# A change to a kernel

A Trainium2 kernel in raw Bass. Each change is traced through the code before it is run; then its result is given, and at the end why.

## The inputs

From the reference program:

~~~python
kernel_name = 'mk_gnn_ffn_d2_gnn_r8_ac5d8b'
~~~

The reference program's inputs, by name, type and shape:

~~~text
x: float32 [1250, 1024]
src: int32 [41250]
dst: int32 [41250]
edge_weight: float32 [41250]
L0_gnn_bias: float32 [1024]
L0_ffn_wg: float32 [1024, 8]
L0_ffn_w1: float32 [8, 1024, 512]
L0_ffn_b1: float32 [8, 512]
L0_ffn_w2: float32 [8, 512, 1024]
L0_ffn_b2: float32 [8, 1024]
L1_gnn_W: float32 [1024, 1024]
L1_gnn_b: float32 [1024]
L1_ffn_w1: float32 [4096, 1024]
L1_ffn_w2: float32 [1024, 4096]
~~~

## The kernel

This version passes the check below. Parts that the changes do not touch are left out, as marked.

~~~python
from contextlib import ExitStack
import concourse.bass as bass
from concourse import mybir
F32 = mybir.dt.float32
F16 = mybir.dt.float16
F8 = mybir.dt.float8e4
I32 = mybir.dt.int32
U32 = mybir.dt.uint32
ALU = mybir.AluOpType
ACT = mybir.ActivationFunctionType
AX = mybir.AxisListType
P = 128
N = 1250
D = 1024
NT = (N + P - 1) // P
LAST = N - (NT - 1) * P
NP = NT * P
KD = D // P
E_EDGES = 41250
CH = (E_EDGES + P - 1) // P
CHP = 3 * P
WIN = 32
NW = NP // WIN
G = 10
RING = 5
NG_MAX = (CH + G - 1) // G
NE = 8
HID = 512
CAP = 2 * ((N + NE - 1) // NE)
SM = [P, P, CAP - 2 * P]
KH = HID // P
FH = 4096
KF = FH // P
SX = 1024.0
SW = 256.0
SH = 64.0
MAGIC = 12582912.0
LN_EPS = 1e-5
Q_EPS = 1e-5
class Steps:
    def __init__(self, eng, sem, base=0):
        self.eng, self.sem, self.base, self.n = eng, sem, base, 0
    def at(self, base):
        self.base, self.n = base, 0
    def inc(self, ins):
        ins.then_inc(self.sem, 1)
        self.n += 1
    def wait(self):
        self.eng.wait_ge(self.sem, self.base + self.n)
def build_kernel(nc, x_in, src_in, dst_in, ew_in, bias0_in, wg_in, w1_in, b1_in, w2_in, b2_in,
                 gw_in, gb_in, f1_in, f2_in, out):
    ctx = ExitStack()
    with ctx:
        OFF_X = (nc.sbuf_base + 31) // 32 * 32
        OFF_MISC = OFF_X + NT * D * 4
        OFF_LN = OFF_MISC + 14336
        OFF_AT = OFF_LN + 26624
        OFF_BIG = OFF_AT + 2 * NT * NP * 2
        END = nc.sbuf_usable_end
        cur = {"x": OFF_X, "misc": OFF_MISC, "ln": OFF_LN, "at": OFF_AT, "big": OFF_BIG}
        lim = {"x": OFF_MISC, "misc": OFF_LN, "ln": OFF_AT, "at": OFF_BIG, "big": END, "wide": END}
        def sb(area, name, shape, dt):
            n = 1
            for d in shape[1:]:
                n *= d
            size = (n * (2 if dt == F16 else 1 if dt == F8 else 4) + 31) // 32 * 32
            off = cur[area]
            cur[area] = off + size
            assert cur[area] <= lim[area], (area, name, cur[area] - lim[area])
            return nc.alloc_sbuf_tensor_at(name, shape, dt, offset=off)
        def restart(area, off):
            cur[area] = off
        def sem(name):
            return ctx.enter_context(nc.semaphore(name))
        x = sb("x", "x", [P, NT, D], F32)
        iota_r = sb("misc", "iota_r", [P, NP], F16)
# ... lines 77 to 89 left out
        rows_i = sb("misc", "rows_i", [1, 2, 48], I32)
# ... lines 91 to 109 left out
        st_wh = sb("ln", "st_wh", [P, 2, D], F32)
        st_wl = sb("ln", "st_wl", [P, 2, D], F32)
        restart("ln", OFF_LN)
        gx = sb("ln", "gx", [P, 2, 2 * D], F16)
        eo = sb("ln", "eo", [P, 2, D], F32)
        b2b = sb("ln", "b2b", [P, D], F32)
        ht32 = sb("ln", "ht32", [P, 2, CAP], F32)
        htl = sb("ln", "htl", [P, KH, CAP], F16)
        at_h = sb("at", "at_h", [P, NT, NP], F16)
        at_l = sb("at", "at_l", [P, NT, NP], F16)
        wt_h = sb("big", "wt_h", [P, NT, D], F16)
        wt_l = sb("big", "wt_l", [P, NT, D], F16)
        src_t = sb("big", "src_t", [P, CHP], F32)
        dst_t = sb("big", "dst_t", [P, CHP], F32)
        ewh_t = sb("big", "ewh_t", [P, CHP], F16)
        ewl_t = sb("big", "ewl_t", [P, CHP], F16)
        src_g = sb("big", "src_g", [P, 2, RING], F32)
        st_e = sb("big", "st_e", [P, 2, RING, 96], F16)
        big_mark = cur["big"]
        oh = sb("big", "oh", [P, RING, NP], F16)
        abs_in = sb("big", "abs_in", [P, 2, 2048], F32)
        restart("big", big_mark)
        nat_i = sb("big", "nat_i", [P, 2, 3, P], I32)
        nat_f = sb("big", "nat_f", [P, 2, 3, P], F32)
        nat_w = sb("big", "nat_w", [P, 3, P], F32)
        ew32_t = sb("big", "ew32_t", [P, CHP], F32)
        cm = sb("big", "cm", [P, 2, 3], F32)
        cmb = sb("big", "cmb", [P, 6, 48], F16)
        q_iota = sb("big", "q_iota", [48, CHP], F32)
        w_lo = sb("big", "w_lo", [48, 2], F32)
        ov = sb("big", "ov", [48, 2, CHP], F32)
        j_iota = sb("big", "j_iota", [48, 40], F32)
        kk = sb("big", "kk", [48, 8], F32)
        kk16 = sb("big", "kk16", [48, 2], F16)
        restart("big", OFF_BIG)
        wstage = sb("big", "wstage", [P, 4, 2048], F32)
        w1h = sb("big", "w1h", [P, KD, HID], F16)
        w1l = sb("big", "w1l", [P, KD, HID], F16)
        w2h = sb("big", "w2h", [P, KH, D], F16)
        w2l = sb("big", "w2l", [P, KH, D], F16)
        xdh = sb("big", "xdh", [P, KD, CAP], F16)
        xdl = sb("big", "xdl", [P, KD, CAP], F16)
        hth = sb("big", "hth", [P, KH, CAP], F16)
        restart("big", OFF_BIG + 32768)
        logits = sb("big", "logits", [P, NT, NE], F32)
        lmax = sb("big", "lmax", [P, NT, 8], F32)
        lidx = sb("big", "lidx", [P, NT, 8], U32)
        lidf = sb("big", "lidf", [P, NT, 8], F32)
        mask = sb("big", "mask", [P, 2, NT, NE], F16)
        tot_e = sb("big", "tot_e", [P, NE, 2 * NT], F32)
        scan_m = sb("big", "scan_m", [P, NE, 2 * NT], F32)
        scan_o = sb("big", "scan_o", [P, NE, 2 * NT], F32)
        loc3 = sb("big", "loc3", [P, 2 * NT, NE], F32)
        loc3b = sb("big", "loc3b", [P, 2 * NT, NE], F32)
        rt = sb("big", "rt", [P, 12, 2 * NT], F32)
        iota_lo = sb("big", "iota_lo", [P, P], F32)
        tok_f = sb("big", "tok_f", [P, 2 * NT], F32)
        oh_lo = sb("big", "oh_lo", [P, 2 * NT, P], F16)
        oh_hi = sb("big", "oh_hi", [P, 2 * NT, 3 * NE], F16)
        oh_hi2 = sb("big", "oh_hi2", [P, 2 * NT, 3 * NE], F16)
        valid_m = sb("big", "valid_m", [P, 2, NT, NE], F16)
        restart("big", OFF_BIG + 57344)
        back = sb("big", "back", [P, 4, D], F32)
        restart("big", OFF_BIG)
        gwt_h = sb("big", "gwt_h", [P, KD, D], F16)
        gwt_l = sb("big", "gwt_l", [P, KD, D], F16)
        hs_mark = cur["big"]
        hs_h = sb("big", "hs_h", [P, NT, D], F16)
        hs_l = sb("big", "hs_l", [P, NT, D], F16)
        h32 = sb("big", "h32", [P, D], F32)
        restart("big", hs_mark + 8192)
        gnat = sb("big", "gnat", [P, 2, D], F32)
        gnh = sb("big", "gnh", [P, 2, D], F16)
        gnl = sb("big", "gnl", [P, 2, D], F16)
# ... lines 184 to 199 left out
        ps = ctx.enter_context(nc.psum_tensor("ps", [P, 8, 512], F32))
        def bank16(b):
            return ps[:, b, :].bitcast(F16)
        xs_d = nc.dram_tensor("xs_d", [NP, 2 * D], F16).ap()
        eo_d = nc.dram_tensor("eo_d", [NE * CAP, D], F32).ap()
        s_pad = sem("s_pad")
        s_edges = sem("s_edges")
        s_x = sem("s_x")
        s_bias = sem("s_bias")
        s_b1 = sem("s_b1")
        s_wg = sem("s_wg")
        s_absin = [sem(f"s_absin{u}") for u in range(2)]
        s_const = sem("s_const")
        s_dv = sem("s_dv")
        s_natf = sem("s_natf")
        s_cmb = sem("s_cmb")
        s_et = sem("s_et")
        s_cmw = sem("s_cmw")
        s_kk = sem("s_kk")
        s_kr = sem("s_kr")
        s_rows = sem("s_rows")
        s_small = sem("s_small")
        s_group = sem("s_group")
        s_st = sem("s_st")
        s_oh = sem("s_oh")
        s_chunk = sem("s_chunk")
        s_win = sem("s_win")
        s_winread = sem("s_winread")
        s_stage = sem("s_stage")
        s_blk = sem("s_blk")
        s_built = sem("s_built")
        s_abs = sem("s_abs")
        s_bn = sem("s_bn")
        s_stat = sem("s_stat")
        s_pl = sem("s_pl")
        s_rstd = sem("s_rstd")
        s_biased = sem("s_biased")
        s_xn = sem("s_xn")
        s_xh = sem("s_xh")
        s_xl = sem("s_xl")
        s_th, s_tl = sem("s_th"), sem("s_tl")
        s_xth, s_xtl = sem("s_xth"), sem("s_xtl")
        s_mm = sem("s_mm")
        s_mmread = sem("s_mmread")
        s_xstore = [sem(f"s_xstore{u}") for u in range(2)]
# ... lines 245 to 293 left out
        s_hqt = sem("s_hqt")
# ... lines 295 to 300 left out
        R_GNN0, R_MOE, R_LIN1 = 0, NT, 2 * NT
        def last_of(i, n, k=1):
            return isinstance(i, int) and i >= n - k
        def hold(eng):
            eng.sem_inc(s_held, 1)
        def pairs(eng, body, n=NT):
            with eng.Fori(0, n // 2 - 1) as j:
                for u in range(2):
                    body(2 * j + u, u)
            for i in (n - 2, n - 1):
                body(i, i % 2)
        @block.sync
        def _(sp):
# ... lines 314 to 330 left out
            sp.dma_start(wg32[:, :, :], wg_in.rearrange("(k p) e -> p k e", p=P)).then_inc(s_wg, 16)
            sp.wait_ge(s_rows, 1)
            for m, w in enumerate((f1_in, f2_in)):
                pieces = w.rearrange("a b -> (a b)").rearrange("(n p c) -> n p c", p=P, c=2048)
# ... lines 335 to 340 left out
            def expert_piece(e, q):
                piece = w1v[e, q] if q < 2 else w2v[e, q - 2]
                sp.dma_start(wstage[:, q, :].rearrange("p (k h) -> p k h", k=4 if q < 2 else 2), piece).then_inc(s_wst[q], 16)
# ... lines 344 to 347 left out
            def store(i, u):
                sp.wait_ge(s_xh, R_MOE + i + 1)
                sp.dma_start(rows_d[i][:, 0:D], xh[:, u, :]).then_inc(s_xstore[u], 16)
                sp.wait_ge(s_xl, R_MOE + i + 1)
                sp.dma_start(rows_d[i][:, D:2 * D], xl[:, u, :]).then_inc(s_xstore[u], 16)
# ... lines 353 to 358 left out
            def expert(e, ep):
                if not last_of(e, NE):
                    for q in range(4):
                        sp.wait_ge(s_wl, 4 * e + q + 1)
                        expert_piece(e + 1, q)
                for s in range(3):
                    u = (ep + s) % 2
                    sp.wait_ge(s_g2r, 3 + 6 * e + 2 * s + 2)
                    sp.dma_start(expert_rows[e][s * P:s * P + SM[s], :], eo[0:SM[s], u, :]).then_inc(s_eout[u], 16)
                if not last_of(e, NE):
                    sp.dma_start(b2b[:, :], b2_in[e + 1].partition_broadcast(P)).then_inc(s_b2, 16)
# ... lines 370 to 372 left out
            def w1_rows(i, u):
                sp.wait_ge(s_gnl, i + 1)
                sp.dma_start(gnat[:, u, :], w1rows[i]).then_inc(s_gn[u], 16)
# ... lines 376 to 388 left out
            res = out[0:(NT - 1) * P, :].rearrange("(t p) d -> t p d", p=P)
            def result(i, u):
                sp.wait_ge(s_f2r, i + 1)
                if last_of(i, NT):
                    sp.dma_start(out[(NT - 1) * P:N, :], out_t[0:LAST, u, :]).then_inc(s_out[u], 16)
                else:
                    sp.dma_start(res[i], out_t[:, u, :]).then_inc(s_out[u], 16)
# ... lines 396 to 400 left out
        def _(pool):
# ... lines 402 to 408 left out
            g.memset(ones32[:, :], 1.0).then_inc(s_const, 1)
            g.iota(iota_r[:, :], [[1, NP]], base=0, channel_multiplier=0, **ok).then_inc(s_const, 1)
            g.iota(q_iota[:, :], [[1, CHP]], base=0, channel_multiplier=0, **ok).then_inc(s_const, 1)
            g.iota(j_iota[:, 0:NG_MAX], [[G, NG_MAX]], base=G, channel_multiplier=0, **ok).then_inc(s_const, 1)
            for k in range(2):
                g.iota(w_lo[:, k:k + 1], [[1, 1]], base=(WIN - 1) * k, channel_multiplier=WIN, **ok).then_inc(s_const, 1)
            pool.wait_ge(s_const, 13)
            g.affine_select(out=id16[:, :], in_=ones16[:, :], pattern=[[-1, P]], compare_op=ALU.is_equal,
                            fill=0.0, base=0, channel_multiplier=1).then_inc(s_const, 1)
            g.affine_select(out=id32[:, :], in_=ones32[:, :], pattern=[[-1, P]], compare_op=ALU.is_equal,
                            fill=0.0, base=0, channel_multiplier=1).then_inc(s_const, 1)
            g.affine_select(out=tri[:, :], in_=ones16[:, :], pattern=[[1, P]], compare_op=ALU.is_ge,
                            fill=0.0, base=0, channel_multiplier=-1).then_inc(s_const, 1)
            def rstd_tile(r, i, k):
                n = NT * r + i
                one = bass.ds(i, 1)
                pool.wait_ge(s_stat, n + 1)
                g.tensor_tensor(rtmp[:, 0:1], mv[:, one, 1], consts[:, 0:1], ALU.add).then_inc(s_pl, 1)
                pool.wait_ge(s_pl, 2 * n + 1)
                g.tensor_tensor(rtmp[:, 1:2], rtmp[:, 0:1], consts[:, 1:2], ALU.pow).then_inc(s_pl, 1)
                pool.wait_ge(s_pl, 2 * n + 2)
                g.tensor_tensor(rstd[:, one], rtmp[:, 1:2], consts[:, k:k + 1], ALU.mult).then_inc(s_rstd, 1)
            with pool.Fori(0, NT) as i:
                rstd_tile(0, i, 2)
            pool.wait_ge(s_bias, 16)
            with pool.Fori(0, NT) as i:
                pool.wait_ge(s_xn, R_GNN0 + i + 1)
                g.tensor_tensor(x[:, i, :], x[:, i, :], bias_b[:, :], ALU.add).then_inc(s_biased, 1)
            with pool.Fori(0, NT) as i:
                rstd_tile(1, i, 2)
            pool.wait_ge(s_mm, 1 + NT)
            g.iota(iota_lo[:, :], [[1, P]], base=0, channel_multiplier=0, **ok).then_inc(s_const, 1)
            g.iota(tok_f[:, :], [[0, 2], [P, NT]], base=0, channel_multiplier=1, **ok).then_inc(s_const, 1)
            g.memset(valid_m[:, :, :, :], 1.0).then_inc(s_const, 1)
            g.memset(scan_m[:, :, :], 1.0).then_inc(s_const, 1)
            pool.wait_ge(s_const, 20)
            for k in range(2):
                g.affine_select(out=valid_m[:, k, NT - 1, :], in_=valid_m[:, k, NT - 1, :],
                                pattern=[[0, NE]], compare_op=ALU.is_ge, fill=0.0, base=LAST - 1,
                                channel_multiplier=-1).then_inc(s_const, 1)
            g.memset(scan_m[:, :, 0:1], 0.0).then_inc(s_const, 1)
            pool.wait_ge(s_toki, 1)
            for u in range(2):
                pool.wait_ge(s_xstore[u], 16 * NT)
            for n in range(3 * NE):
                m = SM[n % 3]
                if n >= 2:
                    pool.wait_ge(s_gtl, n - 1)
                pool.indirect_dma_start(out=gx[0:m, n % 2, :], out_offset=None, in_=xs_d[:, :],
                                        in_offset=bass.IndirectOffsetOnAxis(ap=tok_i[0:m, n:n + 1], axis=0)
                                        ).then_inc(s_g[n % 2], 16)
            for u in range(2):
                pool.wait_ge(s_eout[u], 16 + 16 * 3 * NE // 2)
            for n in range(2 * NT):
                col = (n % 2) * NT + n // 2
                if n >= 4:
                    pool.wait_ge(s_mix, n - 3)
                pool.indirect_dma_start(out=back[:, n % 4, :], out_offset=None, in_=eo_d[:, :],
                                        in_offset=bass.IndirectOffsetOnAxis(ap=slot_i[:, col:col + 1], axis=0)
                                        ).then_inc(s_back[n % 4], 16)
            with pool.Fori(0, NT) as i:
                rstd_tile(2, i, 2)
            pool.wait_ge(s_degp, 1)
            g.tensor_tensor(dinv[:, 0, :], dinv[:, 1, :], consts[:, 1:2].to_broadcast([P, NT]), ALU.pow).then_inc(s_dinv, 1)
            with pool.Fori(0, NT) as i:
                rstd_tile(3, i, 3)
        @block.tensor
        def _(pe):
# ... lines 477 to 496 left out
            last.then_inc(s_kr, 1)
            pe.wait_ge(s_rows, 1)
            with pe.register("pe_chunks") as chunks:
                pe.reg_mov(chunks, 0)
                def window(w, u):
                    groups = pe.value_load(rows_i[0:1, 1, bass.ds(w, 1)], min_val=1, max_val=NG_MAX)
                    pe.wait_ge(s_winread, w + 1)
                    for r in range(3):
                        mm(ps[0:96, 3 * u + r, 0:2], zero16[:, :], zero16[:, 0:2], start=True, stop=False,
                           skip_group_check=True)
                    with pe.Fori(0, groups):
                        n = pe.snap(chunks, min_val=0, max_val=1 << 20)
                        for half in range(2):
                            pe.wait_ge(s_st, n + 5 * half + 5)
                            for c in range(RING):
                                pe.wait_ge(s_oh, n + 5 * half + c + 1)
                                for r in range(3):
                                    cols = slice(512 * r, min(512 * r + 512, NP))
                                    last = mm(ps[0:96, 3 * u + r, 0:cols.stop - cols.start], st_e[:, half, c, :],
                                              oh[:, c, cols], start=False, stop=False, skip_group_check=True)
                                last.then_inc(s_chunk, 1)
                        pe.reg_add(chunks, chunks, G)
                    for r in range(3):
                        last = mm(ps[0:96, 3 * u + r, 0:2], zero16[:, :], zero16[:, 0:2], start=False, stop=True,
                                  skip_group_check=True)
                    last.then_inc(s_win, 1)
# ... lines 523 to 541 left out
            def product(n, u, rh, rl):
                pe.wait_ge(s_xth, n + 1)
                pe.wait_ge(s_xtl, n + 1)
                pe.wait_ge(s_mmread, n + 1)
                for k in range(KD):
                    for a, (lhs, rhs) in enumerate(((xth, rh), (xth, rl), (xtl, rh))):
                        for h in range(2):
                            last = mm(ps[:, 2 * u + h, :], lhs[:, u, k, :], rhs[:, k, h * 512:(h + 1) * 512],
                                      start=(k == 0 and a == 0), stop=(k == KD - 1 and a == 2))
                last.then_inc(s_mm, 1)
            def normalised(r, body):
                transposes(r, 0)
                def step(i, u):
                    if not last_of(i, NT):
                        transposes(r + i + 1, 1 - u)
                    body(i, u)
                pairs(pe, step)
            pe.wait_ge(s_winread, 2 + NW)
            pe.wait_ge(s_built, 2 + NT)
            normalised(R_GNN0, lambda i, u: product(R_GNN0 + i, u, wt_h, wt_l))
            pe.wait_ge(s_small, 3)
            def logits_of(i, u):
                n = R_MOE + i
                pe.wait_ge(s_xth, n + 1)
                pe.wait_ge(s_xtl, n + 1)
                pe.wait_ge(s_mmread, n + 1)
                for k in range(KD):
                    for a, lhs in enumerate((xth, xtl)):
                        last = mm(ps[:, 6 + u, 0:2 * NE], lhs[:, u, k, :], wgs[:, k, :],
                                  start=(k == 0 and a == 0), stop=(k == KD - 1 and a == 1))
                last.then_inc(s_mm, 1)
# ... lines 573 to 582 left out
            def gathered(e, ep):
                for s in range(3):
                    m, n, u = SM[s], 3 * e + s, (ep + s) % 2
                    pe.wait_ge(s_g[u], 8 * n - 8 * u + 16)
                    for part, (b, read, done) in enumerate(((4, s_gch, s_gth), (5, s_gcl, s_gtl))):
                        pe.wait_ge(read, n + 1)
                        hold(pe)
                        for k in range(KD):
                            c = part * D + k * P
                            last = tr(bank16(b)[:, k * P:k * P + m], gx[0:m, u, c:c + P], id16[0:m, 0:m])
                        last.then_inc(done, 1)
# ... lines 594 to 620 left out
            def w1_t(i, u):
                pe.wait_ge(s_gnh, i + 1)
                pe.wait_ge(s_wth, i + 1)
                for k in range(KD):
                    tr(bank16(4)[:, k * P:(k + 1) * P], gnh[:, u, k * P:(k + 1) * P], id16[:, :])
                pe.wait_ge(s_gnl, 2 + i + 1)
                pe.wait_ge(s_wtl, i + 1)
                for k in range(KD):
                    last = tr(bank16(5)[:, k * P:(k + 1) * P], gnl[:, u, k * P:(k + 1) * P], id16[:, :])
                last.then_inc(s_wtp, 1)
# ... lines 631 to 678 left out
            def ffn_out(i):
                def hidden_t(q):
                    for k in range(KD):
                        last = tr(bank16(7 - q % 2)[:, k * P:(k + 1) * P], hq[:, (8 * q + k) * P:(8 * q + k + 1) * P], id16[:, :])
                    last.then_inc(s_hqt, 1)
                pe.wait_ge(s_hq, 2 + i + 1)
                hidden_t(0)
# ... lines 686 to 701 left out
            ffn_out(0)
            def ffn(i, u):
                ffn_in(i + 1, 1 - u)
                ffn_out(i)
# ... lines 706 to 710 left out
        def _(act):
# ... lines 712 to 718 left out
            act.sem_inc(s_ge, 4)
            def window(w, u, j, blk, ub):
                act.wait_ge(s_win, w + 1)
                act.wait_ge(s_built, blk + 1)
                rows = slice(WIN * j, WIN * j + WIN)
                pw = ps[:, 3 * u:3 * u + 3, :].rearrange("p b c -> p (b c)")
                cp(st_a[rows, ub, :], pw[0:32, 0:NP], ACT.Copy).then_inc(s_stage, 1)
                cp(st_wh[rows, ub, :], pw[32:64, 0:D], ACT.Copy).then_inc(s_stage, 1)
                cp(st_wl[rows, ub, :], pw[64:96, 0:D], ACT.Copy).then_inc(s_stage, 1)
                act.wait_ge(s_stage, 3 * w + 3)
                act.sem_inc(s_winread, 1)
            def abs_piece(n, u):
                act.wait_ge(s_absin[u], 8 * n - 8 * u + 16)
                cp(abs_in[:, u, :], abs_in[:, u, :], ACT.Abs, accum_out=abs_acc[:, bass.ds(n, 1)]).then_inc(s_abs, 1)
            window(0, 0, 0, 0, 0)
            with act.Fori(0, NW // 8 - 1) as bb:
# ... lines 735 to 739 left out
            def high(n, u):
                act.wait_ge(s_xn, n + 1)
                cp(xh[:, u, :], xn[:, u, :], ACT.Copy).then_inc(s_xh, 1)
            def copy_high(n, u):
                act.wait_ge(s_th, n + 1)
                cp(xth[:, u, :, :].rearrange("p k c -> p (k c)"), bank16(4), ACT.Copy).then_inc(s_xth, 1)
            def normalised(r, body, stored=False):
                high(r, 0)
                high(r + 1, 1)
                copy_high(r, 0)
                def step(i, u):
                    if not last_of(i, NT):
                        act.wait_ge(s_mm, r + i + 1)
                        copy_high(r + i + 1, 1 - u)
                    if not last_of(i, NT, 2):
                        act.wait_ge(s_tl, r + i + 1)
                        if stored:
                            act.wait_ge(s_xstore[u], 16 * i + 32 - 16 * u)
                        high(r + i + 2, u)
                    body(i, u)
                pairs(act, step)
            act.wait_ge(s_built, 2 + NT)
            normalised(R_GNN0, lambda i, u: None)
            act.wait_ge(s_tl, R_MOE)
# ... lines 764 to 768 left out
            def split_high(e, q):
                act.wait_ge(s_wst[q], 16 * e + 16)
                w = w1h[:, 4 * q:4 * q + 4, :] if q < 2 else w2h[:, 2 * q - 4:2 * q - 2, :]
                cp(w.rearrange("p k h -> p (k h)"), wstage[:, q, :], ACT.Copy, scale=SW).then_inc(s_wh, 1)
            def gathered(e):
                for s in range(3):
                    m = SM[s]
                    act.wait_ge(s_gth, 3 * e + s + 1)
                    cp(xdh[:, :, s * P:s * P + m], bank16(4).rearrange("p (k c) -> p k c", k=KD)[:, :, 0:m],
                       ACT.Copy).then_inc(s_gch, 1)
# ... lines 779 to 802 left out
            def w1_part(i, u):
                act.wait_ge(s_gn[u], 8 * i - 8 * u + 16)
                act.wait_ge(s_wtp, i + 1)
                cp(gnh[:, u, :], gnat[:, u, :], ACT.Copy, scale=SW).then_inc(s_gnh, 1)
                act.wait_ge(s_wtp, 1 + i + 1)
                cp(gwt_h[:, :, bass.ds(i * P, P)], bank16(4).rearrange("p (k c) -> p k c", k=KD), ACT.Copy).then_inc(s_wth, 1)
            pairs(act, w1_part, KD)
            def h_high(i, u):
                act.wait_ge(s_mmread, 2 + R_LIN1 + i + 1)
                flat = hs_h[:, :, :].rearrange("p t d -> p (t d)")
                cp(flat[:, bass.ds(i * D, D)], h32[:, :], ACT.Copy, scale=dinv[:, 1, bass.ds(i, 1)]).then_inc(s_hsh, 1)
            act.wait_ge(s_dinv2, 2)
            normalised(R_LIN1, h_high)
            act.wait_ge(s_sw, 2)
            with act.Fori(0, 16) as j:
                for u in range(4):
# ... lines 819 to 822 left out
                    cp(fy[:, u % 2, :], fnat[:, u, :], ACT.Identity, bias=sw[:, 6:7],
                       scale=fwinv[:, bass.ds(j, 1)]).then_inc(s_fy, 1)
            def ffn_in(i, u):
                act.wait_ge(s_xqt, i + 1)
                cp(xqt[:, u, :, :].rearrange("p k c -> p (k c)"), bank16(6), ACT.Copy).then_inc(s_xqc, 1)
                act.wait_ge(s_hq, i + 1)
                for n in range(8):
                    act.wait_ge(s_f1, 8 * i + n + 1)
                    cp(hf[:, u, n * 512:(n + 1) * 512], ps[:, n % 4, :], ACT.Gelu, scale=fs[:, u, 3:4]).then_inc(s_ge, 1)
            def ffn_out(i):
                for q in range(4):
                    act.wait_ge(s_hqt, 4 * i + q + 1)
                    cp(hqt[:, 8 * q:8 * q + 8, :].rearrange("p k c -> p (k c)"), bank16(7 - q % 2), ACT.Copy).then_inc(s_hqc, 1)
            act.wait_ge(s_fc, 2 + 64)
# ... lines 837 to 846 left out
        def _(dve):
            v = nc.vector
            steps = Steps(dve, s_dv)
            def do(ins):
                steps.inc(ins)
                steps.wait()
# ... lines 853 to 864 left out
            v.memset(nat_i[:, 0, 2, :], -1).then_inc(s_pad, 1)
            v.memset(nat_i[:, 1, 2, :], NP - 1).then_inc(s_pad, 1)
            v.memset(nat_w[:, 2, :], 0.0).then_inc(s_pad, 1)
            v.memset(sw[:, 6:7], MAGIC).then_inc(s_small, 1)
# ... lines 869 to 897 left out
            steps.inc(v.tensor_copy(kk16[:, 0:1], kk[:, 1:2]))
            v.tensor_scalar(kk16[:, 1:2], kk[:, 4:5], 1.0, None, ALU.add).then_inc(s_kk, 1)
            dve.wait_ge(s_kr, 1)
            v.tensor_copy(rows_i[:, :, :].rearrange("p a w -> p (a w)"), ps[0:1, 5, 0:96]).then_inc(s_rows, 1)
            dve.wait_ge(s_rows, 1)
            dve.wait_ge(s_b1, 16)
            v.tensor_scalar(b1c[:, :, :], b1c[:, :, :], SH, None, ALU.mult).then_inc(s_small, 1)
            dve.wait_ge(s_wg, 16)
            do(v.tensor_scalar(wg32[:, :, :], wg32[:, :, :], SW, None, ALU.mult))
            do(v.tensor_copy(wgs[:, :, 0:NE], wg32[:, :, :]))
            v.tensor_tensor(wgs[:, :, NE:2 * NE], wg32[:, :, :], wgs[:, :, 0:NE], ALU.subtract).then_inc(s_small, 1)
            def statistics(n, i):
                hold(dve)
                for h in range(2):
                    v.bn_stats(stats[:, h, :], x[:, i, h * 512:(h + 1) * 512]).then_inc(s_bn, 1)
                dve.wait_ge(s_bn, 3 * n + 2)
                hold(dve)
                v.bn_aggr(mv_one[:, :], stats[:, :, :]).then_inc(s_bn, 1)
                dve.wait_ge(s_bn, 3 * n + 3)
                v.tensor_copy(mv[:, i, :], mv_one[:, :]).then_inc(s_stat, 1)
            dve.wait_ge(s_x, 32)
            with dve.Fori(0, NT) as i:
                statistics(i, i)
            with dve.register("dve_chunks") as chunks, dve.register("dve_first") as first:
                dve.reg_mov(chunks, 0)
                def window(w):
                    dve.reg_load(first, rows_i[0:1, 0, bass.ds(w, 1)])
                    groups = dve.value_load(rows_i[0:1, 1, bass.ds(w, 1)], min_val=1, max_val=NG_MAX)
                    with dve.Fori(0, groups):
                        n = dve.snap(chunks, min_val=0, max_val=1 << 20)
                        at = dve.snap(first, min_val=0, max_val=CHP - G)
                        for half in range(2):
                            five = bass.ds(at + 5 * half, RING)
                            dve.wait_ge(s_chunk, n + 5 * half + 5)
                            v.tensor_copy(src_g[:, half, :], src_t[:, five])
                            st = st_e[:, half, :, :]
                            v.tensor_tensor(st[:, :, 0:WIN], iota_r[:, bass.ds(w * WIN, WIN)].unsqueeze(1).to_broadcast([P, RING, WIN]),
                                            dst_t[:, five].unsqueeze(2).to_broadcast([P, RING, WIN]),
                                            ALU.is_equal).then_inc(s_group, 5)
                            dve.wait_ge(s_group, n + 5 * half + 5)
                            v.tensor_tensor(st[:, :, WIN:2 * WIN], st[:, :, 0:WIN],
                                            ewh_t[:, five].unsqueeze(2).to_broadcast([P, RING, WIN]), ALU.mult)
                            v.tensor_tensor(st[:, :, 2 * WIN:3 * WIN], st[:, :, 0:WIN],
                                            ewl_t[:, five].unsqueeze(2).to_broadcast([P, RING, WIN]),
                                            ALU.mult).then_inc(s_st, 5)
                            for c in range(RING):
                                dve.wait_ge(s_chunk, n + 5 * half + c + 6)
                                v.tensor_scalar(oh[:, c, :], iota_r[:, 0:NP], src_g[:, half, c:c + 1], None,
                                                ALU.is_equal).then_inc(s_oh, 1)
                        dve.reg_add(chunks, chunks, G)
                        dve.reg_add(first, first, G)
                def block_parts(b, ub):
                    dve.wait_ge(s_stage, 12 * b + 12)
                    v.tensor_copy(at_h[:, b, :], st_a[:, ub, :]).then_inc(s_blk, 1)
                    v.tensor_tensor(st_wh[:, ub, :], st_wh[:, ub, :], st_wl[:, ub, :], ALU.add).then_inc(s_blk, 1)
                    dve.wait_ge(s_blk, 3 * b + 2)
                    v.tensor_tensor(at_l[:, b, :], st_a[:, ub, :], at_h[:, b, :], ALU.subtract)
                    v.tensor_copy(wt_h[:, b, :], st_wh[:, ub, :]).then_inc(s_blk, 1)
                    dve.wait_ge(s_blk, 3 * b + 3)
                    v.tensor_tensor(wt_l[:, b, :], st_wh[:, ub, :], wt_h[:, b, :], ALU.subtract).then_inc(s_built, 1)
                window(0)
                with dve.Fori(0, NW // 8 - 1) as bb:
                    for k in range(1, 9):
                        window(8 * bb + k)
                        if k % 4 == 0:
                            block_parts(2 * bb + k // 4 - 1, k // 4 - 1)
                for w in range(NW - 7, NW):
                    window(w)
                    if w % 4 == 0:
                        block_parts(w // 4 - 1, (w // 4 - 1) % 2)
                block_parts(NT - 1, (NT - 1) % 2)
            def norm(r, i, u):
                dve.wait_ge(s_rstd, r + i + 1)
                v.tensor_scalar(xn[:, u, :], x[:, i, :], mv[:, i, 0:1], rstd[:, bass.ds(i, 1)], ALU.subtract, ALU.mult).then_inc(s_xn, 1)
            def low(n, u):
                dve.wait_ge(s_xh, n + 1)
                v.tensor_tensor(xl[:, u, :], xn[:, u, :], xh[:, u, :], ALU.subtract).then_inc(s_xl, 1)
            def copy_low(n, u):
                dve.wait_ge(s_tl, n + 1)
                v.tensor_copy(xtl[:, u, :, :].rearrange("p k c -> p (k c)"), bank16(5)).then_inc(s_xtl, 1)
            def normalised(r, body, stored=False):
                norm(r, 0, 0)
                norm(r, 1, 1)
                low(r, 0)
                low(r + 1, 1)
                copy_low(r, 0)
                def step(i, u):
                    if not last_of(i, NT):
                        dve.wait_ge(s_mm, r + i + 1)
                        copy_low(r + i + 1, 1 - u)
                    if not last_of(i, NT, 2):
                        norm(r, i + 2, u)
                        low(r + i + 2, u)
                    body(i, u)
                pairs(dve, step)
            def pair_banks(u):
                return ps[:, 2 * u:2 * u + 2, :].rearrange("p b c -> p (b c)")
            def gnn0(i, u):
                dve.wait_ge(s_biased, i + 1)
                dve.wait_ge(s_mm, 1 + R_GNN0 + i + 1)
                v.scalar_tensor_tensor(out=x[:, i, :], in0=pair_banks(u), scalar=1.0 / (SX * SW), in1=x[:, i, :],
                                       op0=ALU.mult, op1=ALU.add).then_inc(s_mmread, 1)
                dve.wait_ge(s_mmread, 2 + R_GNN0 + i + 1)
                statistics(NT + i, i)
            normalised(R_GNN0, gnn0)
            def logits_of(i, u):
                dve.wait_ge(s_mm, 1 + R_MOE + i + 1)
                v.tensor_reduce(logits[:, i, :], ps[:, 6 + u, 0:2 * NE].rearrange("p (a e) -> p e a", a=2), AX.X,
                                ALU.add).then_inc(s_mmread, 1)
            normalised(R_MOE, logits_of)
            dve.wait_ge(s_mmread, 2 + R_MOE + NT)
            dve.wait_ge(s_const, 23)
            do(v.tensor_scalar(logits[:, :, :], logits[:, :, :], 1.0 / (SX * SW), None, ALU.mult))
            for t in range(NT):
                steps.inc(v.max(lmax[:, t, :], logits[:, t, :]))
            steps.wait()
            for t in range(NT):
                steps.inc(v.max_index(lidx[:, t, :], lmax[:, t, :], logits[:, t, :]))
            v.tensor_tensor(rt[:, 0, 0:NT], lmax[:, :, 1], lmax[:, :, 0], ALU.subtract).then_inc(s_gd, 1)
            steps.wait()
# ... lines 1018 to 1065 left out
            def split_low(e, q):
                dve.wait_ge(s_wh, 4 * e + q + 1)
                hi, lo = (w1h, w1l) if q < 2 else (w2h, w2l)
                part = slice(4 * q, 4 * q + 4) if q < 2 else slice(2 * q - 4, 2 * q - 2)
                flat = "p k h -> p (k h)"
                v.scalar_tensor_tensor(out=lo[:, part, :].rearrange(flat), in0=wstage[:, q, :], scalar=SW,
                                       in1=hi[:, part, :].rearrange(flat), op0=ALU.mult, op1=ALU.subtract).then_inc(s_wl, 1)
            def gathered(e):
                for s in range(3):
                    m = SM[s]
                    dve.wait_ge(s_gtl, 3 * e + s + 1)
                    v.tensor_copy(xdl[:, :, s * P:s * P + m],
                                  bank16(5).rearrange("p (k c) -> p k c", k=KD)[:, :, 0:m]).then_inc(s_gcl, 1)
# ... lines 1079 to 1103 left out
            def w1_part(i, u):
                dve.wait_ge(s_gnh, i + 1)
                dve.wait_ge(s_wtp, i + 1)
                v.scalar_tensor_tensor(out=gnl[:, u, :], in0=gnat[:, u, :], scalar=SW, in1=gnh[:, u, :],
                                       op0=ALU.mult, op1=ALU.subtract).then_inc(s_gnl, 1)
                dve.wait_ge(s_wtp, 1 + i + 1)
                v.tensor_copy(gwt_l[:, :, bass.ds(i * P, P)], bank16(5).rearrange("p (k c) -> p k c", k=KD)).then_inc(s_wtl, 1)
            pairs(dve, w1_part, KD)
            for i in range(NT):
# ... lines 1113 to 1119 left out
            dve.wait_ge(s_deg, 1)
            v.tensor_scalar(dinv[:, 1, :], ps[:, 6, 0:NT], 1.0, None, ALU.add).then_inc(s_degp, 1)
            dve.wait_ge(s_dinv, 1)
            v.tensor_scalar(dinv[:, 1, :], dinv[:, 0, :], SH, None, ALU.mult).then_inc(s_dinv2, 1)
            v.tensor_scalar(dinv[:, 2, :], dinv[:, 0, :], 1.0 / SH, None, ALU.mult).then_inc(s_dinv2, 1)
            dve.wait_ge(s_dinv2, 2)
            dve.wait_ge(s_bias, 32)
            def lin1(i, u):
                dve.wait_ge(s_hsl, i + 1)
                dve.wait_ge(s_mm, 1 + R_LIN1 + i + 1)
                v.scalar_tensor_tensor(out=h32[:, :], in0=pair_banks(u), scalar=1.0 / (SX * SW), in1=bias_b[:, :],
                                       op0=ALU.mult, op1=ALU.add).then_inc(s_mmread, 1)
                dve.wait_ge(s_hsh, i + 1)
                v.scalar_tensor_tensor(out=hs_l[:, i, :], in0=h32[:, :], scalar=dinv[:, 1, bass.ds(i, 1)],
                                       in1=hs_h[:, i, :], op0=ALU.mult, op1=ALU.subtract).then_inc(s_hsl, 1)
            normalised(R_LIN1, lin1)
            def agg(i, u):
                dve.wait_ge(s_agg, i + 1)
                v.scalar_tensor_tensor(out=x[:, i, :], in0=pair_banks(u), scalar=dinv[:, 2, bass.ds(i, 1)], in1=x[:, i, :],
                                       op0=ALU.mult, op1=ALU.add).then_inc(s_aggread, 1)
                dve.wait_ge(s_aggread, 2 + i + 1)
                statistics(3 * NT + i, i)
# ... lines 1142 to 1146 left out
            do(v.reciprocal(sw[:, 4:6], sw[:, 2:4]))
            v.tensor_copy(fwinv[:, 0:8], sw[:, 4:5].to_broadcast([P, 8])).then_inc(s_sw, 1)
            v.tensor_copy(fwinv[:, 8:16], sw[:, 5:6].to_broadcast([P, 8])).then_inc(s_sw, 1)
            def clip_high(n):
                dve.wait_ge(s_fy, 4 + n + 1)
                v.tensor_scalar(fq[:, n % 2, :], fy[:, n % 2, :], -MAGIC, 1.0, ALU.add, ALU.min).then_inc(s_fq, 1)
            def clip_low(n):
                dve.wait_ge(s_ft, n + 1)
                if n < 32:
                    dst = w1q[:, :, n * P:(n + 1) * P]
                else:
                    b, o = (n - 32) // 8, (n - 32) % 8
                    dst = w2q[:, 8 * b:8 * b + 8, o * P:(o + 1) * P]
                v.tensor_scalar(dst, bank16(4 + n % 2).rearrange("p (k c) -> p k c", k=KD), -1.0, None,
                                ALU.max, saturate=False).then_inc(s_fc, 1)
# ... lines 1162 to 1167 left out
            def dq(ins):
                qsteps.inc(ins)
                qsteps.wait()
            def quantise(i, u):
                qsteps.at(0 if isinstance(i, int) and i == 0 else 10 * i - 5)
                dve.wait_ge(s_rstd, 3 * NT + i + 1)
                one = bass.ds(i, 1)
                dq(v.tensor_scalar(xn_f[:, u, :], x[:, i, :], mv[:, i, 0:1], rstd[:, one], ALU.subtract, ALU.mult))
                dq(v.tensor_reduce(fs[:, u, 0:1], xn_f[:, u, :], AX.X, ALU.max, apply_absolute_value=True))
                dq(v.tensor_scalar(fs[:, u, 1:2], fs[:, u, 0:1], Q_EPS, 1.0 / 127.0, ALU.max, ALU.mult))
                v.tensor_tensor(fs[:, u, 3:4], fs[:, u, 1:2], sw[:, 2:3], ALU.mult)
                dq(v.reciprocal(fs[:, u, 2:3], fs[:, u, 1:2]))
                dq(v.tensor_scalar(xn_f[:, u, :], xn_f[:, u, :], fs[:, u, 2:3], MAGIC, ALU.mult, ALU.add))
                v.tensor_scalar(xq[:, u, :], xn_f[:, u, :], -MAGIC, 127.0, ALU.add, ALU.min).then_inc(s_xq, 1)
            def quantise_hidden(i, u):
                qsteps.at(10 * i + 5 if last_of(i, NT) else 10 * i + 10)
                for n in range(8):
                    dve.wait_ge(s_ge, 4 + 8 * i + n + 1)
                    last = v.tensor_reduce(hm[:, u, n:n + 1], hf[:, u, n * 512:(n + 1) * 512], AX.X, ALU.max,
                                           apply_absolute_value=True)
                dq(last)
                dq(v.tensor_reduce(fs[:, u, 8:9], hm[:, u, :], AX.X, ALU.max))
                dq(v.tensor_scalar(fs[:, u, 9:10], fs[:, u, 8:9], Q_EPS, 1.0 / 127.0, ALU.max, ALU.mult))
                v.tensor_tensor(fs[:, u, 11:12], fs[:, u, 9:10], sw[:, 3:4], ALU.mult)
                dq(v.reciprocal(fs[:, u, 10:11], fs[:, u, 9:10]))
                dq(v.tensor_scalar(hf[:, u, :], hf[:, u, :], fs[:, u, 10:11], MAGIC, ALU.mult, ALU.add))
                v.tensor_scalar(hq[:, :], hf[:, u, :], -MAGIC, 127.0, ALU.add, ALU.min).then_inc(s_hq, 1)
            def result(i, u):
                dve.wait_ge(s_f2, i + 1)
                dve.wait_ge(s_out[u], 8 * i - 8 * u + 16)
                v.scalar_tensor_tensor(out=out_t[:, u, :], in0=ps[:, 4:6, :].rearrange("p b c -> p (b c)"),
                                       scalar=fs[:, u, 11:12], in1=x[:, i, :], op0=ALU.mult, op1=ALU.add).then_inc(s_f2r, 1)
            def ffn(i, u):
                quantise_hidden(i, u)
                if not last_of(i, NT, 2):
                    quantise(i + 2, u)
                result(i, u)
            quantise(0, 0)
            quantise(1, 1)
            pairs(dve, ffn)
_INS = ["x", "src", "dst", "edge_weight", "L0_gnn_bias", "L0_ffn_wg", "L0_ffn_w1", "L0_ffn_b1", "L0_ffn_w2", "L0_ffn_b2",
        "L1_gnn_W", "L1_gnn_b", "L1_ffn_w1", "L1_ffn_w2"]
def kernel(**inputs):
    import numpy as np
    import concourse.bacc as bacc
    from concourse.bass_utils import run_bass_kernel_spmd
    nc = bacc.Bacc("TRN2", target_bir_lowering=False, num_devices=1)
    arrays, args = {}, []
    for name in _INS:
        a = np.ascontiguousarray(inputs[name])
        arrays[f"in_{name}"] = a
        args.append(nc.dram_tensor(f"in_{name}", a.shape, mybir.dt.from_np(a.dtype), kind="ExternalInput").ap())
    out = nc.dram_tensor("out_x", (N, D), F32, kind="ExternalOutput").ap()
    build_kernel(nc, *args, out)
    r = run_bass_kernel_spmd(nc, [arrays], core_ids=[0])
    return r.results[0]["out_x"]
~~~

## The check

Each version is built for the chip and then run in the instruction-level simulator with its race detector on. The run must end, and the outputs must be finite and agree with the reference within bounds. A version can fail by a data race, a semaphore race, a deadlock, NaN or inf, wrong values, a read of memory that it has not written, or a refusal by the build. The simulator fills memory that was never written with NaN and refuses most reads of bytes that still belong to an earlier tile.

## Change 1, to the kernel above

~~~diff
--- before.py
+++ after.py
@@ -123,7 +123,7 @@
         dst_t = sb("big", "dst_t", [P, CHP], F32)
         ewh_t = sb("big", "ewh_t", [P, CHP], F16)
         ewl_t = sb("big", "ewl_t", [P, CHP], F16)
-        src_g = sb("big", "src_g", [P, 2, RING], F32)
+        src_g = sb("big", "src_g", [P, G], F32)
         st_e = sb("big", "st_e", [P, 2, RING, 96], F16)
         big_mark = cur["big"]
         oh = sb("big", "oh", [P, RING, NP], F16)
@@ -219,13 +219,15 @@
         s_kr = sem("s_kr")
         s_rows = sem("s_rows")
         s_small = sem("s_small")
-        s_group = sem("s_group")
+        s_srcg = sem("s_srcg")
+        s_onehot = sem("s_onehot")
         s_st = sem("s_st")
         s_oh = sem("s_oh")
         s_chunk = sem("s_chunk")
         s_win = sem("s_win")
         s_winread = sem("s_winread")
         s_stage = sem("s_stage")
+        s_wsum = sem("s_wsum")
         s_blk = sem("s_blk")
         s_built = sem("s_built")
         s_abs = sem("s_abs")
@@ -430,6 +432,44 @@
                 g.tensor_tensor(rstd[:, one], rtmp[:, 1:2], consts[:, k:k + 1], ALU.mult).then_inc(s_rstd, 1)
             with pool.Fori(0, NT) as i:
                 rstd_tile(0, i, 2)
+            pool.wait_ge(s_rows, 1)
+            with pool.register("pool_chunks") as chunks, pool.register("pool_first") as first:
+                pool.reg_mov(chunks, 0)
+                def window(w):
+                    pool.reg_load(first, rows_i[0:1, 0, bass.ds(w, 1)])
+                    groups = pool.value_load(rows_i[0:1, 1, bass.ds(w, 1)], min_val=1, max_val=NG_MAX)
+                    with pool.Fori(0, groups):
+                        n = pool.snap(chunks, min_val=0, max_val=1 << 20)
+                        at = pool.snap(first, min_val=0, max_val=CHP - G)
+                        for half in range(2):
+                            five = bass.ds(at + 5 * half, RING)
+                            pool.wait_ge(s_chunk, n + 5 * half + 5)
+                            st = st_e[:, half, :, :]
+                            g.tensor_tensor(st[:, :, 0:WIN], iota_r[:, bass.ds(w * WIN, WIN)].unsqueeze(1).to_broadcast([P, RING, WIN]),
+                                            dst_t[:, five].unsqueeze(2).to_broadcast([P, RING, WIN]),
+                                            ALU.is_equal).then_inc(s_onehot, 5)
+                            pool.wait_ge(s_onehot, n + 5 * half + 5)
+                            g.tensor_tensor(st[:, :, WIN:2 * WIN], st[:, :, 0:WIN],
+                                            ewh_t[:, five].unsqueeze(2).to_broadcast([P, RING, WIN]), ALU.mult)
+                            g.tensor_tensor(st[:, :, 2 * WIN:3 * WIN], st[:, :, 0:WIN],
+                                            ewl_t[:, five].unsqueeze(2).to_broadcast([P, RING, WIN]),
+                                            ALU.mult).then_inc(s_st, 5)
+                        pool.reg_add(chunks, chunks, G)
+                        pool.reg_add(first, first, G)
+                def block_sums(b, ub):
+                    pool.wait_ge(s_stage, 12 * b + 12)
+                    g.tensor_tensor(st_wh[:, ub, :], st_wh[:, ub, :], st_wl[:, ub, :], ALU.add).then_inc(s_wsum, 1)
+                window(0)
+                with pool.Fori(0, NW // 8 - 1) as bb:
+                    for k in range(1, 9):
+                        window(8 * bb + k)
+                        if k % 4 == 0:
+                            block_sums(2 * bb + k // 4 - 1, k // 4 - 1)
+                for w in range(NW - 7, NW):
+                    window(w)
+                    if w % 4 == 0:
+                        block_sums(w // 4 - 1, (w // 4 - 1) % 2)
+                block_sums(NT - 1, (NT - 1) % 2)
             pool.wait_ge(s_bias, 16)
             with pool.Fori(0, NT) as i:
                 pool.wait_ge(s_xn, R_GNN0 + i + 1)
@@ -926,34 +966,22 @@
                     with dve.Fori(0, groups):
                         n = dve.snap(chunks, min_val=0, max_val=1 << 20)
                         at = dve.snap(first, min_val=0, max_val=CHP - G)
+                        v.tensor_copy(src_g[:, :], src_t[:, bass.ds(at, G)]).then_inc(s_srcg, G)
+                        dve.wait_ge(s_srcg, n + G)
                         for half in range(2):
-                            five = bass.ds(at + 5 * half, RING)
-                            dve.wait_ge(s_chunk, n + 5 * half + 5)
-                            v.tensor_copy(src_g[:, half, :], src_t[:, five])
-                            st = st_e[:, half, :, :]
-                            v.tensor_tensor(st[:, :, 0:WIN], iota_r[:, bass.ds(w * WIN, WIN)].unsqueeze(1).to_broadcast([P, RING, WIN]),
-                                            dst_t[:, five].unsqueeze(2).to_broadcast([P, RING, WIN]),
-                                            ALU.is_equal).then_inc(s_group, 5)
-                            dve.wait_ge(s_group, n + 5 * half + 5)
-                            v.tensor_tensor(st[:, :, WIN:2 * WIN], st[:, :, 0:WIN],
-                                            ewh_t[:, five].unsqueeze(2).to_broadcast([P, RING, WIN]), ALU.mult)
-                            v.tensor_tensor(st[:, :, 2 * WIN:3 * WIN], st[:, :, 0:WIN],
-                                            ewl_t[:, five].unsqueeze(2).to_broadcast([P, RING, WIN]),
-                                            ALU.mult).then_inc(s_st, 5)
                             for c in range(RING):
                                 dve.wait_ge(s_chunk, n + 5 * half + c + 6)
-                                v.tensor_scalar(oh[:, c, :], iota_r[:, 0:NP], src_g[:, half, c:c + 1], None,
+                                v.tensor_scalar(oh[:, c, :], iota_r[:, 0:NP], src_g[:, 5 * half + c:5 * half + c + 1], None,
                                                 ALU.is_equal).then_inc(s_oh, 1)
                         dve.reg_add(chunks, chunks, G)
                         dve.reg_add(first, first, G)
                 def block_parts(b, ub):
                     dve.wait_ge(s_stage, 12 * b + 12)
                     v.tensor_copy(at_h[:, b, :], st_a[:, ub, :]).then_inc(s_blk, 1)
-                    v.tensor_tensor(st_wh[:, ub, :], st_wh[:, ub, :], st_wl[:, ub, :], ALU.add).then_inc(s_blk, 1)
-                    dve.wait_ge(s_blk, 3 * b + 2)
+                    dve.wait_ge(s_wsum, b + 1)
+                    v.tensor_copy(wt_h[:, b, :], st_wh[:, ub, :]).then_inc(s_blk, 1)
+                    dve.wait_ge(s_blk, 2 * b + 2)
                     v.tensor_tensor(at_l[:, b, :], st_a[:, ub, :], at_h[:, b, :], ALU.subtract)
-                    v.tensor_copy(wt_h[:, b, :], st_wh[:, ub, :]).then_inc(s_blk, 1)
-                    dve.wait_ge(s_blk, 3 * b + 3)
                     v.tensor_tensor(wt_l[:, b, :], st_wh[:, ub, :], wt_h[:, b, :], ALU.subtract).then_inc(s_built, 1)
                 window(0)
                 with dve.Fori(0, NW // 8 - 1) as bb:
@@ -1191,6 +1219,8 @@
                 v.tensor_tensor(fs[:, u, 11:12], fs[:, u, 9:10], sw[:, 3:4], ALU.mult)
                 dq(v.reciprocal(fs[:, u, 10:11], fs[:, u, 9:10]))
                 dq(v.tensor_scalar(hf[:, u, :], hf[:, u, :], fs[:, u, 10:11], MAGIC, ALU.mult, ALU.add))
+                if not isinstance(i, int) or i > 0:
+                    dve.wait_ge(s_hqt, 4 * i)
                 v.tensor_scalar(hq[:, :], hf[:, u, :], -MAGIC, 127.0, ALU.add, ALU.min).then_inc(s_hq, 1)
             def result(i, u):
                 dve.wait_ge(s_f2, i + 1)
@@ -1198,13 +1228,20 @@
                 v.scalar_tensor_tensor(out=out_t[:, u, :], in0=ps[:, 4:6, :].rearrange("p b c -> p (b c)"),
                                        scalar=fs[:, u, 11:12], in1=x[:, i, :], op0=ALU.mult, op1=ALU.add).then_inc(s_f2r, 1)
             def ffn(i, u):
-                quantise_hidden(i, u)
-                if not last_of(i, NT, 2):
-                    quantise(i + 2, u)
+                quantise_hidden(i + 1, 1 - u)
+                if not last_of(i, NT, 3):
+                    quantise(i + 3, 1 - u)
                 result(i, u)
-            quantise(0, 0)
-            quantise(1, 1)
-            pairs(dve, ffn)
+            for i in range(2):
+                quantise(i, i)
+            quantise_hidden(0, 0)
+            quantise(2, 0)
+            with dve.Fori(0, NT // 2 - 2) as j:
+                for u in range(2):
+                    ffn(2 * j + u, u)
+            for i in range(NT - 4, NT - 1):
+                ffn(i, i % 2)
+            result(NT - 1, (NT - 1) % 2)
 _INS = ["x", "src", "dst", "edge_weight", "L0_gnn_bias", "L0_ffn_wg", "L0_ffn_w1", "L0_ffn_b1", "L0_ffn_w2", "L0_ffn_b2",
         "L1_gnn_W", "L1_gnn_b", "L1_ffn_w1", "L1_ffn_w2"]
 def kernel(**inputs):
~~~

### Trace

1. Hunks in order.
 - `src_g` goes from `[P, 2, RING]` to `[P, G]`, 40 bytes either way.
 - `s_group` becomes `s_srcg` and `s_onehot`; `s_wsum` is new.
 - Pool gains `window` and `block_sums`: it reads `rows_i`, `iota_r`, `dst_t`, `ewh_t`, `ewl_t`, `st_wl`, writes `st_e` and `st_wh`, and increments `s_onehot`, `s_st`, `s_wsum`.
 - DVE `window` keeps one `src_g` copy per group and the `oh` builds.
 - DVE `block_parts` loses the add, and `s_blk` drops to two per block.
 - `quantise_hidden` gains a wait on `s_hqt`.
 - DVE `ffn` moves `quantise_hidden(i + 1)` and `quantise(i + 3)` ahead of `result(i)`.

2. Does Pool read tables that are ready? `pool.wait_ge(s_rows, 1)` is met by DVE's `v.tensor_copy(rows_i...).then_inc(s_rows, 1)`, the only printed increment. `iota_r` is Pool's own, covered by `pool.wait_ge(s_const, 13)`. The lines that fill `dst_t`, `ewh_t` and `ewl_t` are left out, so that part is not guessed at. `rows_i` itself is covered.

3. `st_e` reuse. The waits imply that `s_chunk` starts at 10. Group n=0, half 0 waits for 5 and half 1 for 10, both met. At n=10, half 0 waits for 15, meaning five chunks done, exactly the previous readers of half 0. At n=20, half 1 waits for 30, meaning 20 done, and its last readers were chunks 15 to 19. The overwrite is ordered.

4. RAW inside Pool. The compare increments `s_onehot` by 5, and `pool.wait_ge(s_onehot, n + 5 * half + 5)` sees 5, 10, 15, ... from that single source. The first multiply has no increment; the second adds 5 to `s_st`. The Trainium skill's GPSIMD page says that each core starts N+1 when its share of N is finished and that completion needs all eight. Both multiplies cover the same partitions, so completion of the second covers the first. PE's `s_st` wait of n+5·half+5 matches.

5. Operand rules on Pool: every operand is SBUF and elementwise per partition, with broadcasts of step zero on inputs. No PSUM operand appears. Mixed F16 and F32 inputs with `is_equal` are something the Trainium skill does not forbid; Pool already runs add, pow and mult through `tensor_tensor`. Some doubt about the builder remains.

6. Register loops. Pool loads `first` and `groups` per window as DVE does; `chunks` starts at 0 and gains G per group on Pool, DVE and PE alike. Windows are 0, then 1..32 (bb 0..3), then 33..39, which makes 40. Block calls: b=0 after window 4, b=7 after window 32, b=8 after 36, b=9 at the end. These match DVE.

7. `src_g` RAW: the copy increments `s_srcg` by 10, and the wait is n+10: 10, 20, and so on. One source, satisfied before the first `oh` read. `bass.ds(at, G)` with `at` at most CHP-G stays inside `src_t`.

8. `src_g` WAR. Formerly the `s_chunk` wait before each half's copy proved the old readers finished. Now the copy for n=10 follows `oh` of chunk 9, whose wait was 0+5+4+6=15, proving only chunks 0 to 4. So no semaphore orders the read of column 9 before the copy. Both instructions are on DVE. The vector page says the queue is one in-order queue, and PSUM's page calls it strict FIFO. The vector page's hazard is a read after a write, where the reader sees stale data. Here an earlier streaming read is followed by a later write through the same pipe, and the scalar is loaded per partition before its stream. The value is safe by FIFO datapath order. Whether the detector counts such a pair is not settled by a page; this stays the main risk. The passing code does guard one comparable case, `h32`, with `dve.wait_ge(s_hsl, i + 1)`, which may be caution.

9. `oh` reuse is unchanged: chunk q waits for q+6, so q-4 chunks are done, which frees slot q mod 5.

10. Block handoff. ACT makes 12 `s_stage` increments per block. Pool waits for 12b+12, adds in place into `st_wh`, increments `s_wsum` to b+1. DVE copies `at_h` (s_blk 2b+1), waits for `s_wsum` b+1, copies `wt_h` (2b+2), waits for 2b+2, then computes `at_l` and `wt_l`. For b=0 that is 1, 2; for b=9 it is 19, 20. Both residuals read finished high parts.
 ACT rewrites `st_wh`/`st_wl` slot ub for block b+2 only after `s_built` (start 2) reaches b+3, i.e. after block b is built, which follows `s_wsum`. Pool's read of `st_wl` is therefore finished too.

11. Could the window phase lock? Pool's earlier `rstd_tile(0, ...)` needs `s_stat` from statistics that DVE runs before its windows. Pool's window 4 depends only on `s_chunk`; DVE's block 0 needs Pool's sum after window 4, which needs `s_stage` 12, i.e. windows 0 to 3. PE can finish window 3 once window 4 is not required: it closes window 3 by itself with `last.then_inc(s_win, 1)`. No cycle.

12. Later aliases of `st_e`, `dst_t` and `st_wh`: Pool's reads lead through `s_st`, `s_chunk` and `s_win`, and through `s_wsum` and `s_built`, into PE's product. Writers that wait on `s_mm` are behind them; those on SP are partly left out.

13. The `qsteps` bases. Order now: q0 at 0, q1 at 5, h0 at 10, q2 at 15, h1 at 20, q3 at 25. The formulas 10i-5 and 10i+10 give the same. The Fori covers i=0..5, then 6, 7, 8. ffn(6) has h7 (80) and q9 (85); ffn(7) has h8 at 90; ffn(8) has h9, with `last_of(9, NT)`, at 95. All agree.

14. `hq` reuse: writing tile 1 waits for `s_hqt` 4, tile 5 for 20, tile 9 for 36. `hidden_t` increments four times per tile, and ACT's `4 * i + q + 1` confirms start 0. PE's reads of the single `hq` are done. This wait replaces the ordering that `result` used to give.

15. Slot reuse in the new order. `quantise(i + 3, 1 - u)` overwrites `xn_f`, `xq` and `fs` 0..3 of tile i+1, after all eight of its Gelu increments were waited for. `fs[:, u, 11:12]` of tile i is read in `result(i)` before hidden(i+2) rewrites it; `hf` slots are guarded by ACT's `s_hq` wait.

16. Deadlock in the tail: hidden(i+1) needs PE's transposes of tile i. Those need `hq(i)` and perhaps `s_f2r` of i-1, and `result(i-1)` is already issued. ffn_in(i+1) needs `xq(i+1)`, issued two trips earlier. `ffn_out` is partly left out; nothing printed forms a cycle.

17. Weighing: counts, block handoff, `hq` guard and schedule all close. The riskiest new access is the single `src_g` overwritten by DVE while DVE's own last `oh` reads lack a semaphore; in-order streaming on the one DVE queue closes it for the data. Next is Pool's acceptance of the mixed-dtype compare. The forecast is a pass, with a data race as the main alternative.

Verdict before the run: it passes the check (chance of passing: 66 in 100).

### Result

The version was refused by the build.

~~~text
AssertionError: tensor_tensor on nc.gpsimd: is_equal with in0 dt.float16, in1 dt.float32 and out dt.float16 has no Pool-engine datapath: with a floating-point out the Pool engine runs only pow, or add, subtract and mult on floating-point inputs (neuron-cc: NCC_IBIR766 "the Pool engine only supports pow/add/subtract/mult for float TensorTensor", or NCC_IXCG966 / NCC_IXCG083 when in0 is a 32- or 64-bit integer); use nc.vector.tensor_tensor
  line 1258, in kernel: build_kernel(nc, *args, out)
  line 402, in build_kernel: @block.gpsimd
  line 462, in _: window(0)
  line 448, in window: g.tensor_tensor(st[:, :, 0:WIN], iota_r[:, bass.ds(w * WIN, WIN)].unsqueeze(1).to_broadcast([P, RING, WIN]),
~~~

## Trying a fix

The build refuses the `g.tensor_tensor` in Pool's new `window`: its operation is `is_equal`, in0 is `iota_r` (float16), in1 is `dst_t` (float32), and `st` is float16. With a floating-point out, Pool runs only pow, add, subtract and mult, so a matching input dtype would not help. The change set this off by moving the compare from `v` to `g`; step 5 left only a doubt about it. The two `ALU.mult` calls and the add in `block_sums` are allowed forms, and no other printed Pool `tensor_tensor` compares. A repair can compute the one-hots on DVE, after the same `s_chunk` count, and hand them over through `s_onehot`; Pool keeps both multiplies. Step 8's unguarded `src_g` overwrite in that DVE loop also needs a wait for the earlier `oh` reads.

~~~diff
--- before.py
+++ after.py
@@ -446,7 +446,4 @@
                             pool.wait_ge(s_chunk, n + 5 * half + 5)
                             st = st_e[:, half, :, :]
-                            g.tensor_tensor(st[:, :, 0:WIN], iota_r[:, bass.ds(w * WIN, WIN)].unsqueeze(1).to_broadcast([P, RING, WIN]),
-                                            dst_t[:, five].unsqueeze(2).to_broadcast([P, RING, WIN]),
-                                            ALU.is_equal).then_inc(s_onehot, 5)
                             pool.wait_ge(s_onehot, n + 5 * half + 5)
                             g.tensor_tensor(st[:, :, WIN:2 * WIN], st[:, :, 0:WIN],
@@ -967,7 +964,13 @@
                         n = dve.snap(chunks, min_val=0, max_val=1 << 20)
                         at = dve.snap(first, min_val=0, max_val=CHP - G)
+                        dve.wait_ge(s_oh, n)
                         v.tensor_copy(src_g[:, :], src_t[:, bass.ds(at, G)]).then_inc(s_srcg, G)
                         dve.wait_ge(s_srcg, n + G)
                         for half in range(2):
+                            five = bass.ds(at + 5 * half, RING)
+                            dve.wait_ge(s_chunk, n + 5 * half + 5)
+                            v.tensor_tensor(st_e[:, half, :, 0:WIN], iota_r[:, bass.ds(w * WIN, WIN)].unsqueeze(1).to_broadcast([P, RING, WIN]),
+                                            dst_t[:, five].unsqueeze(2).to_broadcast([P, RING, WIN]),
+                                            ALU.is_equal).then_inc(s_onehot, 5)
                             for c in range(RING):
                                 dve.wait_ge(s_chunk, n + 5 * half + c + 6)
~~~

The compare returns to an engine that ran it before, and Pool keeps only float mult and add. `s_onehot` still rises by 5 per half, so Pool's wait fits. DVE's next compare into a half follows `s_chunk`, hence PE's reads and Pool's multiplies behind `s_st`. The wait for `n` on `s_oh` counts exactly the earlier `oh` builds. The remaining risks are an unseen alias on Pool's reads and the reordered quantisation tail; a pass is likelier. Chance of passing: 80 in 100.

The patched version failed with a data race.

~~~text
RaceCondition: Single-core race (core 0)
WRITE(xn_77) without proper synchronization with prior op READ(st_a_82) which is DVE instruction #630, but this WRITE is only synchronized with DVE instructions through #629.
Prior Instruction I-9702 : DVE TensorTensor wait:S[s_blk]>=20 out=[dt.float16@at_l_91_set+11520:[[12800, 128], [1, 1280]]] in=[dt.float32@st_a_82_set+1280:[[2560, 128], [1, 1280]], dt.float16@at_h_90_set+11520:[[12800, 128], [1, 1280]]] op=AluOpType.subtract 
[cut]
~~~

### A second try, on top of the first

The refusal is gone, and this race, hidden by it, belongs to the change's `block_parts`. The first cause holds. The reader named, DVE instruction #630, is the subtraction into `at_l`: it waits for `s_blk` 20, which is 2b+2 at b=9, and reads `st_a`. The write to `xn`, which shares bytes with `st_a`, is synchronised only through #629, likely the `wt_h` copy just before. The kernel above issued `at_l` before `wt_h` and then waited for 3b+3, so that wait covered the read. The change put `at_l` after the last `s_blk` wait, and nothing DVE awaits between it and the write to `xn` covers it. The message is cut. The repair issues `at_l` after a wait for 2b+1 and before `wt_h`, so the existing wait for 2b+2 covers it.

~~~diff
--- before.py
+++ after.py
@@ -983,7 +983,8 @@
                     v.tensor_copy(at_h[:, b, :], st_a[:, ub, :]).then_inc(s_blk, 1)
                     dve.wait_ge(s_wsum, b + 1)
+                    dve.wait_ge(s_blk, 2 * b + 1)
+                    v.tensor_tensor(at_l[:, b, :], st_a[:, ub, :], at_h[:, b, :], ALU.subtract)
                     v.tensor_copy(wt_h[:, b, :], st_wh[:, ub, :]).then_inc(s_blk, 1)
                     dve.wait_ge(s_blk, 2 * b + 2)
-                    v.tensor_tensor(at_l[:, b, :], st_a[:, ub, :], at_h[:, b, :], ALU.subtract)
                     v.tensor_tensor(wt_l[:, b, :], st_wh[:, ub, :], wt_h[:, b, :], ALU.subtract).then_inc(s_built, 1)
                 window(0)
~~~

The wait for 2b+1 covers `at_h` before `at_l` reads it. The next increment comes from `wt_h`, queued behind `at_l`, so 2b+2 proves that `st_a` was read before `norm` writes `xn`. Counts stay at two per block, and DVE waits for nothing from another engine that it did not await before. The remaining risk is a later race, in an unprinted alias or in the reordered `quantise` and `result` calls, whose printed reuses are covered by waits. Chance of passing: 80 in 100.

The patched version passed the check.

The run confirms both repairs together, for the check; the patched version was not run on a chip. The patch cures the refusal and the `at_l` race, and gives up only Pool's compare. `dve.wait_ge(s_oh, n)` was never tested alone, so its need is not proven. Pool's kept `s_chunk` wait asks for nothing that its `s_onehot` wait does not already imply. That `#629` is the `wt_h` copy remains an inference from the printed order.

## Why change 1 failed

The deciding rule comes from the build's message: on Pool, a `tensor_tensor` with a floating-point output may run pow, or add, subtract and mult on floating-point inputs. Before the change the compare stood on `nc.vector`, outside that rule.

The second fault has another rule: a write must be ordered after every earlier read of the same bytes, and the detector does not take one DVE queue as that order. An awaited increment of a later DVE compute instruction does supply it. Before the change, the `wt_h` copy issued after `at_l` did so.

On a chip. The build refuses this version, so no program exists and nothing reaches a chip.

The trace in hindsight. Step 5 went wrong. It weighed the mixed dtypes and never asked whether the operation itself is legal on Pool. The printed Pool `tensor_tensor` calls of the kernel before the change use `ALU.add`, `ALU.pow` and `ALU.mult`. Pool's `ALU.is_equal` there is the `compare_op` of `affine_select`, a different instruction. Step 17 ranked this doubt second.

Step 10 followed the new order of `block_parts` and asked whether the high parts were finished before the residuals read them. It did not ask what still proved that `at_l` had finished reading `st_a`, and step 12 left `st_a` out of its aliases.

Step 8 counted rightly that a wait for 15 proves only chunks 0 to 4. Its claim that the scalar is loaded before its stream rests on no page it names. The race on `st_a` shows that the detector does count a DVE read followed by an unordered DVE write. It makes an objection to `src_g` likely, though no run had that pair without the added `s_oh` wait.

To carry over. When a change moves a `tensor_tensor` from the Vector engine to Pool, check the ALU operation together with the input and output dtypes: with a floating-point output, Pool runs only pow, or add, subtract and mult on floating-point inputs. A comparison accepted in `affine_select` is no evidence for `tensor_tensor`. When a change reorders instructions around a wait, ask which reads that wait also proved finished, and whether a later tile shares their bytes.
